# A change to a kernel

A Trainium2 kernel in raw Bass. Each change is traced through the code before it is run; then its result is given, and at the end why.

## The inputs

From the reference program:

~~~python
kernel_name = 'mk_seq_preln_d1_jaxref_r8_dd3721'
_drawn_inputs = setup_inputs
def setup_inputs(seed: int=0):
    np.random.seed(seed)
    _w = jnp.asarray
    def _L0_attn_setup():
        import jax, jax.numpy as jnp
        import numpy as np
        B, L, D_IN, D_OUT, H, WIN = (1, 256, 128, 128, 16, 64)
        D_H = D_OUT // H
        key = jax.random.key(seed)
        ks = jax.random.split(key, 5)
        s = 0.02
        return {'x': jax.random.normal(ks[0], (B, L, D_IN), dtype=jnp.float32), 'Wq': jax.random.normal(ks[1], (D_IN, D_OUT), dtype=jnp.float32) * s, 'Wk': jax.random.normal(ks[2], (D_IN, D_OUT), dtype=jnp.float32) * s, 'Wv': jax.random.normal(ks[3], (D_IN, D_OUT), dtype=jnp.float32) * s, 'Wo': jax.random.normal(ks[4], (D_OUT, D_IN), dtype=jnp.float32) * s}
    _L0_attn_in = _L0_attn_setup()
    def _L0_ffn_setup():
        import jax, jax.numpy as jnp
        import numpy as np
        TOP_K = 2
        CAPACITY_FACTOR = 1.0
        key = jax.random.key(seed)
        ks = jax.random.split(key, 4)
        sl, bs, hs, ffn, E = (256, 8, 128, 512, 8)
        x = jax.random.normal(ks[0], (sl, bs, hs), dtype=jnp.float32)
        w_router = jax.random.normal(ks[1], (hs, E), dtype=jnp.float32) * 0.02
        w1 = jax.random.normal(ks[2], (E, hs, ffn), dtype=jnp.float32) * 0.02
        w2 = jax.random.normal(ks[3], (E, ffn, hs), dtype=jnp.float32) * 0.02
        bias = jnp.zeros((1, 1, hs), dtype=jnp.float32)
        return {'x': x, 'w_router': w_router, 'w1': w1, 'w2': w2, 'bias': bias}
    _L0_ffn_in = _L0_ffn_setup()
    _d = {'L0_attn_x': _L0_attn_in['x'], 'L0_attn_Wq': _L0_attn_in['Wq'], 'L0_attn_Wk': _L0_attn_in['Wk'], 'L0_attn_Wv': _L0_attn_in['Wv'], 'L0_attn_Wo': _L0_attn_in['Wo'], 'L0_ffn_w_router': _L0_ffn_in['w_router'], 'L0_ffn_w1': _L0_ffn_in['w1'], 'L0_ffn_w2': _L0_ffn_in['w2'], 'L0_ffn_bias': _L0_ffn_in['bias']}
    _x0 = _d['L0_attn_x']
    _d['L0_attn_x'] = jax.random.normal(jax.random.fold_in(jax.random.key(seed), 1), (8, 1024, 128), dtype=_x0.dtype)
    del _x0
    return _d
def setup_inputs(seed=0):
    import zlib
    import numpy as np
    out = dict(_drawn_inputs(seed))
    spreads = {'L0_ffn_bias': (0.0, 0.1)}
    factors = {'L0_attn_Wq': 8.0,
     'L0_attn_Wk': 8.0,
     'L0_attn_Wv': 8.0,
     'L0_attn_Wo': 7.971,
     'L0_ffn_w_router': 5.303,
     'L0_ffn_w1': 4.756,
     'L0_ffn_w2': 4.689}
    for name, (base, spread) in spreads.items():
        noise = np.random.default_rng([zlib.crc32(name.encode()), seed]).standard_normal(out[name].shape)
        drawn = base * np.exp(spread * noise) if base else spread * noise
        out[name] = jnp.asarray(drawn.astype(out[name].dtype))
    for name, factor in factors.items():
        out[name] = (out[name] * factor).astype(out[name].dtype)
    return out
~~~

## The kernel

This version passes the check below. Parts that the changes do not touch are left out, as marked.

~~~python
import concourse.bass as bass
from concourse import mybir
from contextlib import ExitStack
F32 = mybir.dt.float32
F32R = mybir.dt.float32r
BF16 = mybir.dt.bfloat16
I32 = mybir.dt.int32
U32 = mybir.dt.uint32
ALU = mybir.AluOpType
ACT = mybir.ActivationFunctionType
AX = mybir.AxisListType
BATCH, SEQ, D = 8, 1024, 128
H, DH, WIN = 16, 8, 64
E, TOPK, F = 8, 2, 512
T = BATCH * SEQ
CAP = TOPK * T // E
P = 128
NTILE = T // P
TILES = SEQ // P
PAIRS = TILES // 2
NPAIR = NTILE // 2
BLK = WIN
# ... lines 23 to 25 left out
HALF = P // 2
UNIT = 2 * 512
STRIP = 32
ROW = D + E + 1
# ... lines 30 to 35 left out
START = 2
CHUNKS = SPP // 4
ADDED = 16 * 4 * CHUNKS // 2
LN_STEPS = 15
ROUTE_STEPS = 2 + 10 + 3 + 6
COUNTS_READ = 2 + 10 + 3 + 2
MASKS = 19
LATE = 25
def moe_block_kernel(nc, x, wq, wk, wv, wo, w_router, w1, w2, bias, out):
    ctx = ExitStack()
    with ctx:
        def sb(name, shape, dt=F32):
            return ctx.enter_context(nc.sbuf_tensor(name, shape, dt))
        def ps(name, shape):
            return ctx.enter_context(nc.psum_tensor(name, shape, F32))
        def sem(name):
            return ctx.enter_context(nc.semaphore(name))
# ... lines 53 to 57 left out
        wr_sb = sb("wr_sb", [P, E])
        bias_sb = sb("bias_sb", [P, D])
        ident = sb("ident", [P, P])
# ... lines 61 to 67 left out
        before = sb("before", [P, P], BF16)
        ones = sb("ones", [P, P], BF16)
# ... lines 70 to 72 left out
        x_sb = sb("x_sb", [P, NTILE, D])
        stats = sb("stats", [P, 2 * TILES, 6])
        mean = sb("mean", [P, 2 * TILES])
# ... lines 76 to 79 left out
        rs_y = sb("rs_y", [P, 2 * TILES])
        ln1 = sb("ln1", [P, 2, 2, TILES])
        ln2 = sb("ln2", [P, TILES])
        xn = sb("xn", [P, 2, 2, D])
# ... lines 84 to 98 left out
        xbias = sb("xbias", [P, 2, 2, D])
        rows_sb = sb("rows_sb", [P, TILES, ROW])
        xn2T = sb("xn2T", [P, 2, 4 * P])
# ... lines 102 to 105 left out
        r_t = sb("r_t", [P, TILES, E])
        r_oh = sb("r_oh", [P, 2, TILES, E])
        r_sel = sb("r_sel", [P, TILES + 1, E], BF16)
        r_pos = sb("r_pos", [P, TILES, E])
# ... lines 110 to 115 stand in the diff
            pass
        xg = sb("xg", [P, 2, SPP, ROW])
        w1_hl = sb("w1_hl", [P, 2, 2, F], F32R)
        xT_hl = sb("xT_hl", [P, 2, 2, 4 * P], F32R)
        y_sb = sb("y_sb", [P, 2, 4, D])
        hT = sb("hT", [P, 2, FC, 4 * P])
        sT_ps = ps("sT_ps", [P, 2, 2, 512])
        u_ps = ps("u_ps", [P, 512])
        o_ps = ps("o_ps", [P, 512])
        proj_ps = ps("proj_ps", [P, 512])
        tail_ps = ps("tail_ps", [P, 512])
        ATT, LOGITS, COUNTS, MAXIMA = 128, 256, 256, 384
        hidden_ps = [sT_ps[:, i // 2, i % 2, :] for i in range(FC)]
        slotsT_ps = u_ps[:, :]
        y_ps = [o_ps, proj_ps]
# ... lines 131 to 136 left out
        d_route = sem("d_route")
# ... lines 138 to 142 left out
        s_ln = sem("s_ln")
# ... lines 144 to 162 left out
        s_ctxT_sb = sem("s_ctxT_sb")
        s_att = sem("s_att")
        s_x2 = sem("s_x2")
        s_xbias = sem("s_xbias")
        s_out = sem("s_out")
        s_xn2 = sem("s_xn2")
        s_xn2T = sem("s_xn2T")
        s_xn2T_sb = sem("s_xn2T_sb")
        s_lg = sem("s_lg")
        s_lg_sb = sem("s_lg_sb")
        s_shift = sem("s_shift")
        s_rexp = sem("s_rexp")
        s_sel = sem("s_sel")
        s_pos = sem("s_pos")
        s_slot = sem("s_slot")
        s_send = sem("s_send")
# ... lines 179 to 181 left out
        s_scat = sem("s_scat")
        s_sent = sem("s_sent")
        ld_e = [sem(f"ld_e{i}") for i in range(2)]
        ld_g = [[sem(f"ld_g{i}_{c}") for c in range(CHUNKS)] for i in range(2)]
# ... lines 186 to 198 left out
        def _(sp):
            xr = x.rearrange("b (s p) d -> p (b s) d", p=P)
            sp.dma_start(x_sb[:, 0:16, :], xr[:, 0:16, :]).then_inc(ld_x[0], 16)
            for src, dst in ((wq, wq_sb), (wk, wk_sb), (wv, wv_sb)):
                sp.dma_start(dst[:, :], src).then_inc(ld_qkv, 16)
            sp.dma_start(wr_sb[:, :], w_router).then_inc(ld_w, 16)
# ... lines 205 to 209 left out
            sp.dma_start(bias_sb[:, :], bias.rearrange("a b d -> (a b) d").to_broadcast([P, D])).then_inc(ld_w, 16)
            sp.dma_start(x_sb[:, 16:NTILE, :], xr[:, 16:NTILE, :]).then_inc(ld_x[1], 16)
# ... lines 212 to 215 left out
            sp.dma_start(out[T:T + CAP, :].rearrange("(p j) w -> p j w", p=P),
                         empty_rows[:, :, 0:D]).then_inc(d_init, 16)
            out_tiles = out[0:T, :].rearrange("(t p) d -> p t d", p=P)
            def put_out(n):
                sp.wait_ge(s_xbias, n + 1)
                sp.dma_start(out_tiles[:, bass.ds(2 * n, 2), :],
                             xbias[:, bass.ds(n % 2, 1)].rearrange("p o s d -> p (o s) d")).then_inc(s_out, 16)
            def stage(g):
                sp.wait_ge(s_slot, g + 1)
                sp.dma_start(send_rows[:, :, :], rows_sb[:, :, :]).then_inc(s_send, 16)
            def load_weights(e, r):
                sp.dma_start(w1_sb[:, r:r + 1, :], w1_e[:, bass.ds(e, 1), :]).then_inc(ld_e[r], 16)
                sp.dma_start(w2_sb[:, r:r + 1, :, :], w2_e[:, bass.ds(e, 1)]).then_inc(ld_e[r], 16)
# ... lines 229 to 243 left out
            def load_slots(e, r):
                for c in range(CHUNKS):
                    sp.dma_start(xg[:, r:r + 1, 4 * c:4 * c + 4, :].rearrange("p o j w -> p o (j w)"),
                                 slots_e[:, bass.ds(e, 1), 4 * c * ROW:4 * (c + 1) * ROW]).then_inc(ld_g[r][c], 16)
            sp.wait_ge(s_out, 16 * NPAIR)
            sp.wait_ge(d_init, 16 * (E + 1))
            sp.wait_ge(s_scat, 16 * TOPK * NTILE)
            load_slots(0, 0)
            load_slots(1, 1)
            with sp.Fori(1, E // 2) as ee:
                for r in range(2):
                    sp.wait_ge(f_y, CHUNKS * (2 * ee - 1 + r))
                    sp.sem_inc(s_turn_sp, 1)
                    load_weights(2 * ee + r, r)
                    for i in range(2):
                        sp.wait_ge(f_add[i], ADDED * (2 * ee - 1 + r))
                        sp.sem_inc(s_turn_sp, 1)
                    load_slots(2 * ee + r, r)
        @block.gpsimd
        def _(pool):
            pool.memset(ident[:, :], 0.0).then_inc(c_pool, 1)
            pool.memset(headmask[:, :], float(DH) ** -0.5).then_inc(c_pool, 1)
            pool.memset(window[:, :, :], 0.0).then_inc(c_pool, 1)
            pool.memset(before[:, :], 1.0).then_inc(c_pool, 1)
            pool.wait_ge(c_pool, 4)
            pool.affine_select(out=ident[:, :], in_=ident[:, :], compare_op=ALU.not_equal, fill=1.0, base=0,
# ... lines 270 to 275 left out
            for half in range(2):
                rows = slice(half * BLK, half * BLK + BLK)
                pool.wait_ge(c_pool, 7 + 6 * half)
                for w in range(3):
                    if w == 0:
                        pool.memset(window[rows, w, 0:BLK], NEG).then_inc(c_pool, 1)
                    else:
                        pool.affine_select(out=window[rows, w, 0:BLK], in_=window[rows, w, 0:BLK],
                                           compare_op=ALU.is_gt, fill=NEG, base=0, pattern=[[1, BLK]],
                                           channel_multiplier=-1).then_inc(c_pool, 1)
                    pool.affine_select(out=window[rows, w, BLK:P], in_=window[rows, w, BLK:P],
# ... lines 287 to 289 left out
            def late_constants():
                pool.affine_select(out=before[:, :], in_=before[:, :], compare_op=ALU.is_gt, fill=0.0, base=0,
                                   pattern=[[1, P]], channel_multiplier=-1).then_inc(c_pool, 1)
                pool.memset(empty_rows[:, :, :], 0.0).then_inc(c_pool, 1)
                pool.iota(rows_sb[:, :, ROW - 1].bitcast(I32), pattern=[[P, TILES]], base=-SEQ,
                          channel_multiplier=1).then_inc(c_pool, 1)
                pool.iota(erank[:, :], pattern=[[-1, E]], base=E, channel_multiplier=0,
                          allow_small_or_imprecise_dtypes=True).then_inc(c_pool, 1)
                pool.iota(eslot[:, :], pattern=[[CAP, E]], base=0, channel_multiplier=0,
                          allow_small_or_imprecise_dtypes=True).then_inc(c_pool, 1)
# ... lines 300 to 315 stand in the diff
                    pool.wait_ge(s_out, 16 * n)
                pool.tensor_tensor(out=xbias[:, bass.ds(n % 2, 1)].rearrange("p o s d -> p (o s) d"),
                                   in0=x_sb[:, bass.ds(2 * n, 2), :],
                                   in1=bias_sb[:, :].unsqueeze(1).to_broadcast([P, 2, D]),
# ... lines 320 to 330 stand in the diff
                pool.wait_ge(s_scat, 16 * TOPK * TILES * (b - 1))
                pool.sem_inc(s_sent, 1)
            def slot(b, t, first=False, second=False):
                if t == 0 and b > 2:
                    sent(b - 1)
                for half in range(2):
                    pool.wait_ge(s_scoresT, 2 * (b * TILES + t) + half + 1)
                    if not (first or second):
# ... lines 339 to 344 stand in the diff
                slot(0, t, first=True)
            pool.wait_ge(d_init, 16 * (E + 1))
            for t in range(TILES):
                slot(1, t, second=True)
            for b in range(2, BATCH - 1):
                for t in range(TILES):
# ... lines 351 to 366 stand in the diff
                    pool.sem_inc(s_turn_pool, 1)
                    pool.wait_ge(d_init, 16 * (E + 1))
                    for k in range(4):
                        pool.indirect_dma_start(
                            out=out,
                            out_offset=bass.IndirectOffsetOnAxis(
                                ap=xg[:, r, 4 * c + k, ROW - 1:ROW].bitcast(U32), axis=0),
# ... lines 374 to 377 left out
                pool.sem_inc(s_turn_pool, 1)
                pool.wait_ge(f_add[1], ADDED * (2 * ee + r + 1))
                pool.sem_inc(f_added, 1)
            pool.wait_ge(s_out, 16 * NPAIR)
# ... lines 382 to 385 left out
        def _(act):
            def normed(n):
                b, p = n // PAIRS, n % PAIRS
                act.wait_ge(s_ln, 1 if b == 0 else max(b, 2))
                if n >= 2:
                    act.wait_ge(s_xnT, n - 1)
                for s in range(2):
                    last = nc.scalar.activation(xn[:, p % 2, s, :], x_sb[:, 2 * n + s, :], ACT.Identity,
                                                bias=ln1[:, b % 2, 0, 2 * p + s:2 * p + s + 1],
                                                scale=ln1[:, b % 2, 1, 2 * p + s:2 * p + s + 1])
                last.then_inc(s_xn, 1)
            def normed_again(b, h):
                act.wait_ge(s_ln, b + 2)
                act.wait_ge(s_send, START + 16 * (b - 1))
                for t in range(4 * h, 4 * h + 4):
                    last = nc.scalar.activation(rows_sb[:, t, 0:D], x_sb[:, (b - 1) * TILES + t, :], ACT.Identity,
                                                bias=ln2[:, t:t + 1], scale=rs_y[:, t:t + 1])
                last.then_inc(s_xn2, 1)
            def normed_T(n, p):
                act.wait_ge(s_xnT, n + 1)
                nc.scalar.copy(xnT[:, BLK + p * 2 * P:BLK + (p + 1) * 2 * P], proj_ps[:, 0:2 * P]).then_inc(s_xnT_sb, 1)
            def query_key(n, p):
# ... lines 408 to 410 left out
                for h in range(HQ):
                    nc.scalar.activation(qbd[:, p % 2, :, :, h, :].rearrange("p s b q -> p (s b) q"),
                                         proj_ps[:, 0:2 * P].rearrange("p (c q) -> p c q", q=BLK), ACT.Copy,
                                         scale=quadmask[:, h:h + 1])
                nc.scalar.copy(kT[:, BLK + p * 2 * P:BLK + (p + 1) * 2 * P],
                               proj_ps[:, 2 * P:4 * P]).then_inc(s_k_sb, 1)
            def values(n, p):
                act.wait_ge(s_v, n + 1)
                def put(out_rows, rows, ring, first, count, tile):
                    out_v = v_sb[out_rows, ring, first:first + 2 * count - 1:2, :, 0:2 * DH]
                    in_v = proj_ps[rows, tile * P:(tile + count) * P].rearrange("p (t j c) -> p t j c", t=count, c=2 * DH)
                    return nc.scalar.activation(out_v, in_v, ACT.Copy)
                low, high = slice(0, BLK), slice(BLK, P)
                put(slice(0, P), slice(0, P), p, 1, 2, 0)
# ... lines 425 to 431 left out
            def weighted_out(g):
                act.wait_ge(s_pv, 2 * g + 2)
                nc.scalar.copy(u_sb[:, :, :].rearrange("p i q -> p (i q)"), u_ps[:, :]).then_inc(s_u, 1)
# ... lines 435 to 443 stand in the diff
            def slot(b, t, first=False, last=False):
                g = b * TILES + t
                if t == 5 and not first:
                    normed_again_T(b, 0)
# ... lines 448 to 458 left out
                if t == 5 and not first:
                    normed_again_T(b, 1)
# ... lines 461 to 483 left out
            for b in range(1, BATCH - 1):
                for t in range(TILES):
                    slot(b, t)
            for t in range(TILES):
# ... lines 488 to 495 stand in the diff
                nc.scalar.activation(xT_hl[:, c % 2, 0, :], slotsT_ps, ACT.Copy).then_inc(f_xT_hi, 1)
            def experts(ee, last=False):
                for c in range(2 * CHUNKS):
# ... lines 499 to 509 left out
        def _(dve):
            class Chain:
                def __init__(self, done, base):
                    self.done, self.base, self.steps = done, base, 0
                def mark(self, instruction):
                    instruction.then_inc(self.done, 1)
                    self.steps += 1
                def wait(self):
                    dve.wait_ge(self.done, self.base + self.steps)
            def tile_stats(at, tile):
                return nc.vector.bn_stats(stats[:, at, :], x_sb[:, bass.ds(tile, 1), :].rearrange("p o d -> p (o d)"))
            def norms(chain, lo, hi, steps):
                m, v, y, a, d = mean[:, lo:hi], veps[:, lo:hi], rs_y[:, lo:hi], rs_a[:, lo:hi], diff[:, lo:hi]
                for step in steps:
                    chain.wait()
                    if step == 1:
                        nc.vector.tensor_tensor(out=m, in0=stats[:, lo:hi, 1], in1=stats[:, lo:hi, 4], op=ALU.add)
                        nc.vector.tensor_tensor(out=v, in0=stats[:, lo:hi, 2], in1=stats[:, lo:hi, 5], op=ALU.add)
                        chain.mark(nc.vector.tensor_tensor(out=d, in0=stats[:, lo:hi, 1], in1=stats[:, lo:hi, 4],
                                                           op=ALU.subtract))
                    elif step == 2:
                        nc.vector.tensor_scalar(m, m, 0.5, None, ALU.mult)
                        nc.vector.tensor_scalar(v, v, 1.0 / D, EPS, ALU.mult, ALU.add)
                        chain.mark(nc.vector.scalar_tensor_tensor(out=d, in0=d, scalar=0.25, in1=d,
                                                                  op0=ALU.mult, op1=ALU.mult))
                    elif step == 3:
                        chain.mark(nc.vector.tensor_tensor(out=v, in0=v, in1=d, op=ALU.add))
                    elif step == 4:
                        chain.mark(nc.vector.tensor_scalar(rs_i[:, lo:hi], v.bitcast(I32), 1, None,
                                                           ALU.logical_shift_right))
                    elif step == 5:
                        chain.mark(nc.vector.tensor_scalar(y.bitcast(I32), rs_i[:, lo:hi], -1.0, MAGIC, ALU.mult, ALU.add))
                    elif step % 3 == 0:
                        chain.mark(nc.vector.scalar_tensor_tensor(out=a, in0=y, scalar=-0.5, in1=y,
                                                                  op0=ALU.mult, op1=ALU.mult))
                    elif step % 3 == 1:
                        chain.mark(nc.vector.tensor_tensor(out=a, in0=a, in1=v, op=ALU.mult))
                    else:
                        chain.mark(nc.vector.scalar_tensor_tensor(out=y, in0=a, scalar=1.5, in1=y,
                                                                  op0=ALU.add, op1=ALU.mult))
            def keep_norms(chain, lo, seq):
                chain.wait()
# ... lines 552 to 554 left out
            def part_max(u):
                dve.wait_ge(s_fill, u + 1)
                nc.vector.tensor_reduce(kmax[:, u % 2, :], sT_ps[:, u % 2].rearrange("p b (c q) -> p (b c) q", q=32),
                                        AX.X, ALU.max, apply_transpose=True).then_inc(s_kmax, 1)
            def shifts(u):
                dve.wait_ge(s_maxT, u + 1)
                nc.vector.tensor_reduce(negmax[:, :], tail_ps[:, MAXIMA:MAXIMA + P].rearrange("p (k q) -> p q k", q=32),
                                        AX.X, ALU.max, negate=True).then_inc(s_negmax, 1)
# ... lines 563 to 565 left out
                nc.vector.scalar_tensor_tensor(out=negmax_hl[:, :], in0=negmax_hi[:, :], scalar=lowrow[:, 0:1],
                                               in1=negmax[:, :], op0=ALU.mult, op1=ALU.add).then_inc(d_hl, 1)
                dve.wait_ge(d_hl, u + 1)
                nc.vector.tensor_tensor(out=moving[:, u % 2, :, :],
                                        in0=negmax_hl[:, :].unsqueeze(1).to_broadcast([P, 16, 32]),
                                        in1=blocks[:, :, :],
                                        op=ALU.mult).then_inc(s_moving, 1)
# ... lines 573 to 584 left out
            def residual(g):
                dve.wait_ge(s_att, g + 1)
                t = x_sb[:, bass.ds(g, 1), :].rearrange("p o d -> p (o d)")
                nc.vector.tensor_tensor(out=t, in0=tail_ps[:, ATT:ATT + D], in1=t, op=ALU.add).then_inc(s_x2, 1)
            def logits(b):
                dve.wait_ge(s_lg, b)
                nc.vector.tensor_copy(logits_sb[:, :, :].rearrange("p t e -> p (t e)"),
                                      tail_ps[:, LOGITS:LOGITS + TILES * E]).then_inc(s_lg_sb, 1)
            def pick(chain, k, part):
                rank = erank[:, :].unsqueeze(1).to_broadcast([P, TILES, E])
                over_e = r_m[:, :].unsqueeze(2).to_broadcast([P, TILES, E])
                chain.wait()
# ... lines 597 to 613 left out
            def shift(chain, g, part):
                lg = logits_sb[:, :, :]
                if part == 0:
                    chain.mark(nc.vector.tensor_reduce(r_m[:, :], lg, AX.X, ALU.max))
                elif part == 1:
                    chain.wait()
                    chain.mark(nc.vector.tensor_tensor(out=r_sh[:, :, :], in0=lg,
                                                       in1=r_m[:, :].unsqueeze(2).to_broadcast([P, TILES, E]),
                                                       op=ALU.subtract))
                else:
                    chain.wait()
                    nc.vector.tensor_scalar(r_sh[:, :, :], r_sh[:, :, :], LOWEST, None, ALU.max).then_inc(s_shift, 1)
                    dve.wait_ge(s_shift, g + 1)
            def gates(chain, g, part):
                if part == 0:
                    chain.wait()
                    nc.vector.tensor_tensor(out=r_sel[:, 0:TILES, :], in0=r_oh[:, 0, :, :], in1=r_oh[:, 1, :, :],
                                            op=ALU.add).then_inc(s_sel, 1)
                elif part == 1:
                    ids = rows_sb[:, :, ROW - 1].bitcast(I32)
                    dve.wait_ge(s_send, START + 16 * g)
                    nc.vector.tensor_scalar(ids, ids, float(SEQ), None, ALU.add)
                    dve.wait_ge(s_rexp, g + 1)
                    chain.mark(nc.vector.tensor_reduce(r_m[:, :], r_ex[:, :, :], AX.X, ALU.add))
                elif part == 2:
                    chain.wait()
                    chain.mark(nc.vector.reciprocal(r_m[:, :], r_m[:, :]))
                else:
                    chain.wait()
                    chain.mark(nc.vector.tensor_tensor(out=rows_sb[:, :, D:D + E], in0=r_ex[:, :, :],
                                                       in1=r_m[:, :].unsqueeze(2).to_broadcast([P, TILES, E]),
                                                       op=ALU.mult))
# ... lines 646 to 652 stand in the diff
                    chain.wait()
                    chain.mark(nc.vector.tensor_tensor(out=r_cnt[:, :], in0=pos[:, TILES, :], in1=r_cnt[:, :],
                                                       op=ALU.add))
                    return
                chain.wait()
                if part == 1:
                    chain.mark(nc.vector.tensor_scalar(r_t[:, :, :], r_pos[:, :, :], float(CAP), float(1 << 20),
                                                       ALU.is_ge, ALU.mult))
                elif part == 2:
                    chain.mark(nc.vector.tensor_tensor(out=r_pos[:, :, :], in0=r_pos[:, :, :], in1=r_t[:, :, :], op=ALU.add))
                elif part == 3:
                    chain.mark(nc.vector.tensor_tensor(out=r_pos[:, :, :], in0=r_pos[:, :, :],
                                                       in1=eslot[:, :].unsqueeze(1).to_broadcast([P, TILES, E]), op=ALU.add))
                elif part == 4:
                    for k in range(2):
                        last = nc.vector.tensor_tensor(out=r_oh[:, k, :, :], in0=r_oh[:, k, :, :], in1=r_pos[:, :, :],
# ... lines 669 to 677 stand in the diff
            for i, free in enumerate((s_send, s_sent, f_added)):
                nc.vector.memset(scratch[:, i:i + 1], 0.0).then_inc(free, START)
            nc.vector.memset(scratch[:, 15:16], 0.0).then_inc(f_y_sb, 2)
            dve.wait_ge(ld_x[0], 16)
            for t in range(TILES):
                last = tile_stats(t, t)
            chain = Chain(d_ln, 0)
            chain.mark(last)
            norms(chain, 0, TILES, range(1, LN_STEPS))
            keep_norms(chain, 0, 0).then_inc(s_ln, 1)
            dve.wait_ge(c_pool, 7)
            nc.vector.tensor_reduce(quadmask[:, :], headmask[:, :].rearrange("p (g h) -> p h g", g=QUADS),
                                    AX.X, ALU.add)
            nc.vector.tensor_tensor(out=onehot[:, :], in0=ident[:, 0:BLK], in1=ident[:, BLK:P],
                                    op=ALU.add).then_inc(c_dve, 1)
            for b in range(2):
                half = slice(b * HALF, (b + 1) * HALF)
                nc.vector.tensor_reduce(groups[half, :], ident[half, half].rearrange("p (s h c) -> p h c s", s=2, h=2)[:, b, :, :],
                                        AX.X, ALU.max).then_inc(d_groups, 1)
            dve.wait_ge(d_groups, 2)
            nc.vector.tensor_copy(blocks[:, :, :], groups[:, :].unsqueeze(2).to_broadcast([P, 16, 32]))
            nc.vector.tensor_reduce(lowrow[:, :], ident[:, :].rearrange("p (b h c) -> p h b c", b=2, h=2)[:, 1, :, :], AX.XY,
                                    ALU.add, negate=True)
            nc.vector.memset(ones[:, :], 1.0)
            nc.vector.memset(ctx_sb[:, :, :, :], 0.0)
            nc.vector.tensor_tensor(out=fold[:, :], in0=ident[:, 0:BLK], in1=ident[:, BLK:P], op=ALU.add)
# ... lines 704 to 708 left out
            shifts(0)
            def gap(b, t, half, chain, first):
                g = b * TILES + t
# ... lines 712 to 718 stand in the diff
                        dve.wait_ge(ld_x[1], 16)
                    for i in range(4 * half, 4 * half + 4):
                        done = tile_stats(t * TILES + i, (1 + t) * TILES + i)
                    if t == 1 and half == 1:
                        chain.mark(done)
                elif t < 2 and half == 0 and b + 2 < BATCH:
                    tile_stats(TILES + 6 + t, (b + 2) * TILES + 6 + t)
                elif t >= 2 and half == 1 and b + 3 < BATCH:
                    tile_stats(TILES + t - 2, (b + 3) * TILES + t - 2)
            def fill(b, t, half, chain, route, old_route, first=False):
                ahead = b + 2 < BATCH
                hi = 2 * TILES if ahead else TILES
                if (t, half) == (2, 0):
                    if not first:
                        dve.wait_ge(s_xn2, 2 * (b - 1))
                    norms(chain, 0, hi, range(1, 4))
                if (t, half) == (2, 1):
                    norms(chain, 0, hi, range(4, 9))
                if (t, half) == (3, 0):
                    norms(chain, 0, hi, range(9, LN_STEPS))
# ... lines 739 to 741 left out
                    if ahead:
                        dve.wait_ge(s_xn, b * PAIRS + PAIRS)
                        done = keep_norms(chain, TILES, b)
                    if not first:
                        chain.wait()
                        done = nc.vector.scalar_tensor_tensor(out=ln2[:, :], in0=mean[:, 0:TILES], scalar=-1.0,
                                                              in1=rs_y[:, 0:TILES], op0=ALU.mult, op1=ALU.mult)
                    done.then_inc(s_ln, 1)
# ... lines 750 to 766 left out
                if b > 1 and (t, half) == (0, 0):
                    for part in range(1, 4):
                        positions(old_route, b - 2, part)
                if b > 1 and (t, half) == (0, 1):
                    for part in range(4, 6):
                        positions(old_route, b - 2, part)
            def slot(b, t, chain, route, old_route, first=False, last=False):
                g = b * TILES + t
                ahead = t + 1 < TILES or not last
# ... lines 776 to 781 left out
                if b > 1 and t == 0:
                    positions(old_route, b - 2, 0)
                shifts(2 * g + 1)
                fill(b, t, 0, chain, route, old_route, first)
                if ahead:
# ... lines 787 to 790 left out
                if ahead:
                    shifts(2 * g + 2)
                fill(b, t, 1, chain, route, old_route, first)
            def sequence(b, old_route, first=False, last=False):
                chain = Chain(d_ln, LN_STEPS * (b + 1))
# ... lines 796 to 802 stand in the diff
            for b in range(BATCH):
# ... lines 804 to 827 stand in the diff
                shift(route, BATCH - 1, part)
            for part in ("equal", "ranks", "first", "mark"):
                pick(route, 0, part)
            for part in ("others", "largest", "equal", "ranks", "first", "mark"):
                pick(route, 1, part)
            for part in range(4):
                gates(route, BATCH - 1, part)
            for part in range(6):
                positions(route, BATCH - 1, part)
            def split_weights(e, r):
                dve.wait_ge(ld_e[r], 16 * (e - r) + 32)
                dve.sem_inc(s_turn_dve, 1)
# ... lines 840 to 847 left out
            def gated(ee, q, c):
                r = c // CHUNKS
                dve.wait_ge(f_y, q + 1)
                if c < 2:
                    dve.wait_ge(f_added, START + 2 * ee)
                else:
                    dve.wait_ge(f_add[c % 2], 16 * 4 * (ee * CHUNKS + c // 2))
                gate = xg[:, r, (c % CHUNKS) * 4:(c % CHUNKS) * 4 + 4, bass.ds(D + 2 * ee + r, 1)]
                nc.vector.tensor_tensor(out=y_sb[:, c % 2, :, :],
                                        in0=y_ps[c % 2][:, :].rearrange("p (k d) -> p k d", k=4),
                                        in1=gate.to_broadcast([P, 4, D]), op=ALU.mult).then_inc(f_y_sb, 1)
# ... lines 859 to 880 left out
        def _(pe):
            mm = nc.tensor.matmul
# ... lines 883 to 887 left out
            def query_key(n, p):
# ... lines 889 to 891 left out
                mm(proj_ps[:, 2 * P:4 * P], wk_sb[:, :], pair, start=True, stop=True).then_inc(s_qk, 1)
# ... lines 893 to 897 left out
            def fill(t, gp):
                for b in range(2):
                    half = slice(b * HALF, (b + 1) * HALF)
# ... lines 901 to 908 left out
                for blk in range(2):
                    at = (2 * t + blk) * BLK
                    for b in range(2):
                        rows = slice(STRIP * (2 * gp + b), STRIP * (2 * gp + b + 1))
# ... lines 913 to 916 left out
            def maxima_T(u):
                pe.wait_ge(s_kmax, u + 1)
                for i in range(4):
                    last = mm(tail_ps[STRIP * i:STRIP * (i + 1), MAXIMA:MAXIMA + P], kmax[:, u % 2, :], ident[:, :],
                              start=True, stop=True)
                last.then_inc(s_maxT, 1)
            def shifted(u):
                pe.wait_ge(s_moving, u + 1)
                for b in range(2):
                    rows = slice(b * HALF, (b + 1) * HALF)
                    last = mm(sT_ps[:, u % 2, b, :], ones[rows, :], moving[rows, u % 2, :, :].rearrange("p c q -> p (c q)"),
                              start=False, stop=True, skip_group_check=True)
                last.then_inc(s_scoresT, 1)
            def weighted(t, gp):
                for blk in range(2):
                    for c in range(4):
                        b, p2 = c // 2, c % 2
                        last = mm(u_ps[STRIP * c:STRIP * (c + 1), (2 * blk + gp) * P:(2 * blk + gp + 1) * P],
# ... lines 935 to 938 left out
            def weighted_T(g):
                pe.wait_ge(s_u, g + 1)
                for i in range(4):
                    last = nc.tensor.transpose(o_ps[:, i * P:(i + 1) * P], u_sb[:, i, :], ident[:, :])
                last.then_inc(s_uT, 1)
            def context_T(g):
                pe.wait_ge(s_ctx, g + 1)
                for blk in range(2):
                    last = mm(tail_ps[:, blk * BLK:(blk + 1) * BLK], ctx_sb[:, blk, :, :].rearrange("p h c -> p (h c)"),
                              fold[:, :], start=True, stop=True)
                last.then_inc(s_ctxT, 1)
# ... lines 950 to 974 stand in the diff
                g = b * TILES + t
                ahead = t + 1 < TILES or not last
                done, left = not (first and t == 0), not (first and t < 2)
# ... lines 978 to 981 left out
                if left:
                    pe.wait_ge(s_ctxT_sb, g - 1)
                    if t == 6 and not first:
                        router(b, range(4, 8)).then_inc(s_lg, 1)
                    if t == 0 and b > 1:
                        counts(b - 2).then_inc(s_pos, 1)
# ... lines 988 to 995 left out
                if left:
                    pe.wait_ge(s_x2, g - 1)
                    if t == 6 and not first:
                        pe.wait_ge(s_lg_sb, b)
                    if t == 0 and b > 1:
                        pe.wait_ge(d_route, ROUTE_STEPS * (b - 2) + COUNTS_READ)
                maxima_T(2 * g + 1)
                pe.wait_ge(s_exp, 2 * g + 1)
                if ahead:
# ... lines 1005 to 1007 left out
                if t == 5 and not first:
                    pe.wait_ge(s_xn2T_sb, 2 * (b - 1) + 1)
                    normed_again_T(b, 1)
# ... lines 1011 to 1015 left out
                weighted(t, 0)
                if done:
                    if left:
                        pe.wait_ge(s_ctx, g - 1)
# ... lines 1020 to 1025 stand in the diff
                    n = b * PAIRS + (t + 1) // 2
                    if t < 5 or not last:
                        pe.wait_ge(s_k_sb, n + 2)
                    values(n, (t + 1) // 2 % PAIRS)
                if ahead:
                    pe.wait_ge(s_exp, 2 * g + 2)
                    fill((t + 1) % TILES, 1)
                if done:
                    if ahead:
                        pe.wait_ge(s_negmax, 2 * g + 3)
                    pe.wait_ge(s_ctx, g)
                    if t == 5 and not first:
                        router(b, range(0, 4))
                    context_T(g - 1)
                if t == 4 and not first:
                    normed_again_T(b, 0)
# ... lines 1042 to 1059 left out
            pe.wait_ge(c_pool, LATE)
            for b in range(1, BATCH):
                for t in range(TILES):
                    slot(b, t, last=(b == BATCH - 1))
# ... lines 1064 to 1070 stand in the diff
            pe.wait_ge(s_x2, NTILE - 1)
# ... lines 1072 to 1080 stand in the diff
            def slots_T(ee, c):
                pe.wait_ge(ld_g[c // CHUNKS][c % CHUNKS], 16 * ee + 16)
                for k in range(4):
                    last = nc.tensor.transpose(slotsT_ps[:, k * P:(k + 1) * P],
                                               xg[:, c // CHUNKS, (c % CHUNKS) * 4 + k, 0:D], ident[:, :])
                last.then_inc(f_xT, 1)
            def hidden(ee, c, first):
# ... lines 1088 to 1091 left out
                for f in range(FC):
                    if not (first and c == 0):
                        pe.wait_ge(f_gelu, (q - 1) * FC + f + 1)
                    for i, (a, b) in enumerate(PARTS):
                        last = mm(hidden_ps[f], w1_hl[:, r, a, f * P:(f + 1) * P], xT_hl[:, c % 2, b, :],
                                  start=(i == 0), stop=(i == 2))
                    last.then_inc(f_h, 1)
            def results(q, c):
# ... lines 1100 to 1102 left out
                for k in range(4):
                    for f in range(FC):
                        last = mm(y_ps[c % 2][:, k * D:(k + 1) * D], hT[:, c % 2, f, k * P:(k + 1) * P],
                                  w2_sb[:, r, f, :], start=(f == 0), stop=(f == FC - 1))
                last.then_inc(f_y, 1)
            def experts(ee, first=False, last=False):
# ... lines 1109 to 1116 left out
                        results(q - 1, c - 1)
                    elif not first:
                        results(q - 1, 2 * CHUNKS - 1)
                if last:
# ... lines 1121 to 1127 stand in the diff
                experts(ee)
            experts(E // 2 - 1, last=True)
_INS = ["L0_attn_x", "L0_attn_Wq", "L0_attn_Wk", "L0_attn_Wv", "L0_attn_Wo", "L0_ffn_w_router",
        "L0_ffn_w1", "L0_ffn_w2", "L0_ffn_bias"]
def kernel(**inputs):
# ... lines 1133 to 1142 left out
    out = nc.dram_tensor("out_0", (T + CAP, D), _mybir.dt.float32, kind="ExternalOutput").ap()
    moe_block_kernel(nc, *args, out)
    r = _run(nc, [arrays], core_ids=[0])
    return r.results[0]["out_0"][0:T].reshape(BATCH, SEQ, D)
~~~

## The check

Each version is built for the chip and then run in the instruction-level simulator with its race detector on. The run must end, and the outputs must be finite and agree with the reference within bounds. A version can fail by a data race, a semaphore race, a deadlock, NaN or inf, wrong values, a read of memory that it has not written, or a refusal by the build. The simulator fills memory that was never written with NaN and refuses most reads of bytes that still belong to an earlier tile.

## Change 1, to the kernel above

~~~diff
--- before.py
+++ after.py
@@ -110,6 +110,7 @@
         r_cnt = sb("r_cnt", [P, E])
         send_rows = sb("send_rows", [P, TILES, ROW])
         slot_id = sb("slot_id", [P, 2, TILES], I32)
+        slot_last = sb("slot_last", [P, 2, TILES], I32)
         w1_sb = sb("w1_sb", [P, 2, F])
         w2_sb = sb("w2_sb", [P, 2, FC, D])
         with nc.sbuf_tensor("empty_rows", [P, SPP, ROW], F32) as empty_rows:
@@ -300,16 +301,16 @@
                 pool.wait_ge(c_pool, LATE - 1)
                 pool.iota(empty_rows[:, :, ROW - 1].bitcast(I32), pattern=[[1, SPP]], base=T,
                           channel_multiplier=SPP).then_inc(c_pool, 1)
-            def send_tile(rows, j, k):
+            def send_tile(rows, j, k, slots=slot_id):
                 pool.indirect_dma_start(
                     out=slots_dram,
-                    out_offset=bass.IndirectOffsetOnAxis(ap=slot_id[:, k, j:j + 1].bitcast(U32), axis=0),
+                    out_offset=bass.IndirectOffsetOnAxis(ap=slots[:, k, j:j + 1].bitcast(U32), axis=0),
                     in_=rows[:, j, :],
                     in_offset=None, bounds_check=E * CAP - 1, oob_is_err=False).then_inc(s_scat, 16)
-            def send(rows, tiles):
-                for j in tiles:
+            def send(rows, slots):
+                for j in range(TILES):
                     for k in range(2):
-                        send_tile(rows, j, k)
+                        send_tile(rows, j, k, slots)
             def leave(n, early=False):
                 pool.wait_ge(s_x2, 2 * n + 2)
                 if not early:
@@ -320,11 +321,12 @@
                                    op=ALU.add).then_inc(s_xbias, 1)
             turns = [(t, half) for t in range(1, TILES) for half in range(2)][1:]
             turns = sorted(turns + [(3, 0), (5, 0), (7, 0)])
+            turns_last = [(t, half) for t in range(2, 6) for half in range(2) for _ in range(2)]
             def sends(b, t, half):
-                if (t, half) == turns[0]:
+                if (t, half) == (turns if b < BATCH - 1 else turns_last)[0]:
                     pool.wait_ge(s_send, START + 16 * (b - 1))
                     pool.sem_inc(s_turn_pool, 1)
-                for n, turn in enumerate(turns):
+                for n, turn in enumerate(turns if b < BATCH - 1 else turns_last):
                     if turn == (t, half):
                         send_tile(send_rows, n // 2, n % 2)
             def sent(b):
@@ -339,6 +341,8 @@
                         sends(b, t, half)
                     if t % 2 == 1 and half == 1 and not (first and t == 1):
                         leave(b * PAIRS + (t - 3) // 2, early=first and t < 5)
+                    if (b, t, half) == (BATCH - 1, 6, 0):
+                        sent(b)
             late_constants()
             pool.wait_ge(ld_w, 16 * 18)
             for t in range(TILES):
@@ -351,16 +355,13 @@
                     slot(b, t)
             for t in range(TILES):
                 slot(BATCH - 1, t)
-            sent(BATCH - 1)
-            leave(NPAIR - 1)
             pool.wait_ge(s_send, START + 16 * (BATCH - 1))
             pool.sem_inc(s_turn_pool, 1)
-            send(send_rows, range(TILES))
-            pool.wait_ge(s_scat, 16 * TOPK * TILES * (BATCH - 1))
-            pool.sem_inc(s_sent, 1)
+            send(send_rows, slot_id)
+            leave(NPAIR - 1)
             pool.wait_ge(s_slot, BATCH)
             pool.sem_inc(s_turn_pool, 1)
-            send(rows_sb, range(TILES))
+            send(rows_sb, slot_last)
             def add_results(ee, r):
                 for c in range(CHUNKS):
                     pool.wait_ge(f_y_sb, 2 + (2 * ee + r) * CHUNKS + c + 1)
@@ -435,9 +436,21 @@
             def context_T(g):
                 act.wait_ge(s_ctxT, g + 1)
                 nc.scalar.copy(ctxT[:, :], tail_ps[:, 0:P]).then_inc(s_ctxT_sb, 1)
-            def normed_again_T(b, h, bank=o_ps):
+            def normed_again_T(b, h):
                 act.wait_ge(s_xn2T, 2 * (b - 1) + h + 1)
-                nc.scalar.copy(xn2T[:, h, :], bank[:, :]).then_inc(s_xn2T_sb, 1)
+                nc.scalar.copy(xn2T[:, h, :], o_ps[:, :]).then_inc(s_xn2T_sb, 1)
+            def normed_last():
+                act.wait_ge(s_ln, BATCH + 2)
+                act.wait_ge(s_send, START + 16 * (BATCH - 1))
+                for t in range(6):
+                    last = nc.scalar.activation(rows_sb[:, t, 0:D], x_sb[:, (BATCH - 1) * TILES + t, :], ACT.Identity,
+                                                bias=ln2[:, t:t + 1], scale=rs_y[:, t:t + 1])
+                    if t in (3, 5):
+                        last.then_inc(s_xn2, 1)
+            def normed_last_T(part, tiles, bank):
+                act.wait_ge(s_xn2T, 2 * (BATCH - 1) + part + 1)
+                cols = slice(tiles[0] % 4 * P, (tiles[-1] % 4 + 1) * P)
+                nc.scalar.copy(xn2T[:, tiles[0] // 4, cols], bank[:, cols]).then_inc(s_xn2T_sb, 1)
             def gate_exps(g):
                 act.wait_ge(s_shift, g + 1)
                 nc.scalar.activation(r_ex[:, :, :], r_sh[:, :, :], ACT.Exp).then_inc(s_rexp, 1)
@@ -488,8 +501,10 @@
                 slot(BATCH - 1, t, last=True)
             weighted_out(NTILE - 1)
             context_T(NTILE - 1)
-            normed_again_T(BATCH, 0, proj_ps)
-            normed_again_T(BATCH, 1)
+            normed_last()
+            normed_last_T(0, range(0, 4), proj_ps)
+            normed_last_T(1, range(4, 6), o_ps)
+            normed_last_T(2, range(6, 8), u_ps)
             gate_exps(BATCH - 1)
             def slots_hi(q, c):
                 act.wait_ge(f_xT, q + 1)
@@ -646,7 +661,7 @@
             def positions(chain, g, part):
                 if part == 0:
                     dve.wait_ge(s_pos, g + 1)
-                    pos = tail_ps[:, COUNTS:COUNTS + (TILES + 1) * E].rearrange("p (t e) -> p t e", e=E)
+                    pos = (proj_ps if g == BATCH - 2 else tail_ps)[:, COUNTS:COUNTS + (TILES + 1) * E].rearrange("p (t e) -> p t e", e=E)
                     chain.mark(nc.vector.tensor_tensor(out=r_pos[:, :, :], in0=pos[:, 0:TILES, :],
                                                        in1=r_cnt[:, :].unsqueeze(1).to_broadcast([P, TILES, E]),
                                                        op=ALU.add))
@@ -669,9 +684,11 @@
                                                        op=ALU.mult)
                     chain.mark(last)
                 else:
-                    dve.wait_ge(s_sent, START + g)
+                    slots = slot_id if g < BATCH - 1 else slot_last
+                    if g < BATCH - 1:
+                        dve.wait_ge(s_sent, START + g)
                     for k in range(2):
-                        last = nc.vector.tensor_reduce(slot_id[:, k, :], r_oh[:, k, :, :], AX.X, ALU.max)
+                        last = nc.vector.tensor_reduce(slots[:, k, :], r_oh[:, k, :, :], AX.X, ALU.max)
                     last.then_inc(s_slot, 1)
             nc.vector.memset(kT[:, 0:BLK], 0.0)
             nc.vector.memset(xnT[:, 0:BLK], 0.0)
@@ -712,7 +729,7 @@
                 if half == 1 and not (first and t < 2):
                     dve.wait_ge(s_x2, g - 1)
                     done = tile_stats((t - 2) % TILES, g - 2)
-                    if t == 1:
+                    if t == 1 or g == NTILE - 1:
                         chain.mark(done)
                 if first and t < 2:
                     if t == 1 and half == 0:
@@ -796,7 +813,7 @@
                 route = Chain(d_route, ROUTE_STEPS * (b - 1))
                 for t in range(TILES):
                     slot(b, t, chain, route, old_route, first, last)
-                assert chain.steps == LN_STEPS
+                assert chain.steps == LN_STEPS + (b == BATCH - 1)
                 assert old_route is None or old_route.steps == ROUTE_STEPS
                 return None if first else route
             old_route = None
@@ -804,24 +821,29 @@
                 old_route = sequence(b, old_route, first=(b == 0), last=(b == BATCH - 1))
             chain = Chain(d_ln, LN_STEPS * (BATCH + 1))
             route = Chain(d_route, ROUTE_STEPS * (BATCH - 1))
+            for part in range(6):
+                positions(old_route, BATCH - 2, part)
+            chain.steps = 1
+            norms(chain, 0, 6, range(1, 3))
             residual(NTILE - 2)
+            norms(chain, 0, 6, range(3, 5))
             normalise(NTILE - 1)
             dve.wait_ge(s_x2, NTILE - 1)
-            tile_stats(TILES - 2, NTILE - 2)
+            tile_stats(6, NTILE - 2)
+            norms(chain, 0, 6, range(5, LN_STEPS))
+            chain.wait()
+            nc.vector.scalar_tensor_tensor(out=ln2[:, 0:6], in0=mean[:, 0:6], scalar=-1.0, in1=rs_y[:, 0:6],
+                                           op0=ALU.mult, op1=ALU.mult).then_inc(s_ln, 1)
             residual(NTILE - 1)
-            for part in range(6):
-                positions(old_route, BATCH - 2, part)
             dve.wait_ge(s_x2, NTILE)
-            chain.mark(tile_stats(TILES - 1, NTILE - 1))
-            dve.wait_ge(s_xn2, 2 * (BATCH - 1))
-            norms(chain, 0, TILES, range(1, LN_STEPS))
+            chain.mark(tile_stats(7, NTILE - 1))
+            norms(chain, 6, TILES, range(1, LN_STEPS))
             chain.wait()
             dve.wait_ge(s_send, START + 16 * (BATCH - 1))
-            for t in range(TILES):
+            for t in range(6, TILES):
                 last = nc.vector.tensor_scalar(rows_sb[:, t, 0:D], x_sb[:, NTILE - TILES + t, :], mean[:, t:t + 1],
                                                rs_y[:, t:t + 1], ALU.subtract, ALU.mult)
-                if t % 4 == 3:
-                    last.then_inc(s_xn2, 1)
+            last.then_inc(s_xn2, 1)
             logits(BATCH)
             dve.wait_ge(s_lg_sb, BATCH)
             for part in range(3):
@@ -950,25 +972,36 @@
             def project(g):
                 last = mm(tail_ps[:, ATT:ATT + D], ctxT[:, :], wo_sb[:, :], start=True, stop=True)
                 last.then_inc(s_att, 1)
-            def normed_again_T(b, h, bank=o_ps):
+            def normed_again_T(b, h):
                 pe.wait_ge(s_xn2, 2 * (b - 1) + h + 1)
                 for i in range(4):
-                    last = nc.tensor.transpose(bank[:, i * P:(i + 1) * P], rows_sb[:, 4 * h + i, 0:D],
+                    last = nc.tensor.transpose(o_ps[:, i * P:(i + 1) * P], rows_sb[:, 4 * h + i, 0:D],
                                                ident[:, :])
                 last.then_inc(s_xn2T, 1)
+            def normed_last_T(part, tiles, bank):
+                pe.wait_ge(s_xn2, 2 * (BATCH - 1) + part + 1)
+                for i in tiles:
+                    last = nc.tensor.transpose(bank[:, i % 4 * P:(i % 4 + 1) * P], rows_sb[:, i, 0:D], ident[:, :])
+                last.then_inc(s_xn2T, 1)
+            def router_last(part, tiles):
+                pe.wait_ge(s_xn2T_sb, 2 * (BATCH - 1) + part + 1)
+                for i in tiles:
+                    last = mm(tail_ps[:, LOGITS + i * E:LOGITS + (i + 1) * E], xn2T[:, i // 4, (i % 4) * P:(i % 4 + 1) * P],
+                              wr_sb[:, :], start=True, stop=True)
+                return last
             def router(b, tiles):
                 pe.wait_ge(s_xn2T_sb, 2 * (b - 1) + 1 + max(tiles) // 4)
                 for i in tiles:
                     last = mm(tail_ps[:, LOGITS + i * E:LOGITS + (i + 1) * E], xn2T[:, i // 4, (i % 4) * P:(i % 4 + 1) * P],
                               wr_sb[:, :], start=True, stop=True)
                 return last
-            def counts(g):
+            def counts(g, bank=tail_ps):
                 pe.wait_ge(s_sel, g + 1)
                 sel = r_sel[:, :, :].rearrange("p t e -> p (t e)")
                 W = (TILES + 1) * E
-                mm(tail_ps[:, COUNTS:COUNTS + W], before[:, :], sel, start=True, stop=False)
+                mm(bank[:, COUNTS:COUNTS + W], before[:, :], sel, start=True, stop=False)
                 for back in range(1, TILES + 1):
-                    last = mm(tail_ps[:, COUNTS + back * E:COUNTS + W], ones[:, :], sel[:, 0:W - back * E],
+                    last = mm(bank[:, COUNTS + back * E:COUNTS + W], ones[:, :], sel[:, 0:W - back * E],
                               start=False, stop=(back == TILES))
                 return last
             def slot(b, t, first=False, last=False):
@@ -1020,6 +1053,8 @@
                     if t == 5 and not first:
                         pe.wait_ge(s_xn2T_sb, 2 * b)
                     weighted_T(g - 1)
+                if not ahead:
+                    counts(b - 1, proj_ps).then_inc(s_pos, 1)
                 if ahead:
                     maxima_T(2 * g + 2)
                 if t % 2 == 1 and (t < 7 or not last):
@@ -1064,7 +1099,6 @@
             pe.wait_ge(s_exp, 2 * NTILE)
             weighted(TILES - 1, 1)
             pe.wait_ge(s_ctxT_sb, NTILE - 1)
-            counts(BATCH - 2).then_inc(s_pos, 1)
             project(NTILE - 2)
             pe.wait_ge(s_ctx, NTILE - 1)
             weighted_T(NTILE - 1)
@@ -1072,9 +1106,13 @@
             context_T(NTILE - 1)
             pe.wait_ge(s_ctxT_sb, NTILE)
             project(NTILE - 1)
-            normed_again_T(BATCH, 0, proj_ps)
-            normed_again_T(BATCH, 1)
-            router(BATCH, range(TILES)).then_inc(s_lg, 1)
+            pe.wait_ge(d_route, ROUTE_STEPS * (BATCH - 2) + COUNTS_READ)
+            normed_last_T(0, range(0, 4), proj_ps)
+            normed_last_T(1, range(4, 6), o_ps)
+            router_last(0, range(0, 4))
+            router_last(1, range(4, 6))
+            normed_last_T(2, range(6, 8), u_ps)
+            router_last(2, range(6, 8)).then_inc(s_lg, 1)
             pe.wait_ge(s_lg_sb, BATCH)
             counts(BATCH - 1).then_inc(s_pos, 1)
             PARTS = ((0, 0), (0, 1), (1, 0))
@@ -1121,7 +1159,7 @@
                     results(E * CHUNKS - 1, 2 * CHUNKS - 1)
             pe.wait_ge(s_u, NTILE)
             pe.wait_ge(s_exp, 2 * NTILE)
-            pe.wait_ge(s_xn2T_sb, 2 * BATCH)
+            pe.wait_ge(s_xn2T_sb, 2 * (BATCH - 1) + 3)
             slots_T(0, 0)
             experts(0, first=True)
             with pe.Fori(1, E // 2 - 1) as ee:
~~~

### Trace

1. The diff, hunk by hunk.
 - SBUF: adds `slot_last` [P,2,TILES] I32, 64 bytes per partition.
 - Pool: `send_tile`/`send` take a slot buffer; `turns_last` schedules the sends of sequence 5 while b = 7; `sent(b)` is called at (7,6,0); the tail sends sequence 6 from `send_rows`/`slot_id` and sequence 7 from `rows_sb`/`slot_last`.
 - Act: `normed_last` writes `rows_sb` tiles 0..5; `normed_last_T` copies proj_ps, o_ps, u_ps to `xn2T`.
 - DVE: `positions` for g = 6 reads proj_ps; slots for g = 7 go to `slot_last` without the `s_sent` wait; an extra mark at g = 63; the tail is reordered into norms 0..6 and 6..8.
 - PE: `counts(6)` goes to proj_ps in the last slot; three-part transposes and router; the final wait becomes `2*(BATCH-1)+3`.

2. Pool sends. `turns` has 13 + 3 = 16 entries; `turns_last` has t = 2..5, two halves, twice each = 16 entries, indices 0..15, so tiles 0..7 and k 0,1. `sends(b,...)` at b = 7 waits `s_send >= START+16*6` = 98, that is six stages, g = 0..5. `stage(5)` follows `s_slot >= 6`. Does the added `sent(7)` at (7,6,0) suit? `sent(b)` waits `s_scat >= 16*2*8*(b-1)` = 256*6, all sends of sequences 0..5, then increments `s_sent`. All were issued by (5,1). The old `sent(BATCH-1)` stood after the loop with the same argument; the old second increment after sequence 6 is gone. The `s_sent` total: `sent(b-1)` at t = 0 for b = 3..7 gives 5 (arguments 2..6), plus sent(7) gives 6. DVE waits `START+g`: g = 6 needs 8 = 2+6. Enough. g = 7 no longer waits. The count closes.

3. Who needs what at g = 6, part 5? `slot_id` may be overwritten once sequence 5's sends complete; sent(7) covers this. Pool at (7,6,0) waits `s_scoresT` for slot 62, which PE reaches with DVE still in sequence 7, not in the tail. Then Pool issues `leave` at t = 7 half 1: b*PAIRS+2 = 30, needing s_x2 >= 62. `residual(61)` runs in slot 63. No circle: DVE's tail `positions` part 5 waits only on Pool finishing 6,0.

4. Does `leave(NPAIR-1)` after `send(send_rows, slot_id)` matter? The sends of sequence 6 wait `s_send >= 2+16*7` = 114, hence SP `stage(6)`, hence `s_slot >= 7`, from DVE's tail `positions(6)`, which precedes `residual(62)`. SP's order of `put_out` and `stage` is in left-out lines: if SP waits `put_out(31)` (s_xbias 32) before `stage(6)`, Pool would block. The old code ran `leave(31)` first, then awaited stage(6); the old DVE ran residual(62), residual(63), then positions(6). If SP did put_out(31) first, Pool now waits for stage(6), SP waits for leave(31): a deadlock. The deciding lines (229 to 243) are left out. The old `stage(6)` was followed by `s_send >= 114` on DVE before the rows were written, in both orders. That question stays on unseen lines, so the verdict does not rest on it.

5. The first `positions(6)` part 0: waits `s_pos >= 7`. PE's `counts(6, proj_ps)` in slot 63 waits `s_sel >= 7`, from `gates(6, 0)` in DVE's sequence 7 fill, whose position is left out but within sequence slots. The old PE counts came after weighted(7,1); if gates part 0 fell in the last slot's half 1, after `shifts`, could PE stall it? PE's placement is after `weighted(t,0)` and `weighted_T(62)`, with s_exp 2g+1 already met. For the last slot half 1, `ahead` is false, so DVE does not need a later maximum from PE; `fill(b,7,1)` needs route results. Residual there needs s_att of g-2, project(61), issued earlier in slot 63. `normalise(62)` in half 1 would need s_pv/s_uT of 62: `weighted_T(62)` precedes counts. Closes.

6. proj_ps bank in slot 63. Previous user: `values` of the last pair at t = 5 (`t < 7 or not last`), read by Act `put`. Does PE order the new `counts` write after Act's read of proj_ps? `values(31)` is issued at t = 5; increments s_v; Act's `values` then increments a value semaphore (left out), and PE's `weighted(6, ...)` needs v_sb of that sequence's later tiles, so a wait on it is needed before weighted in slots 6 or 7. Tile 7's values come from n = 31, issued at t = 5 with (t+1)//2 = 3. `weighted(7,0)` is before `counts` in PE order and must await those values (wait in lines 1011 to 1015). Act is strict FIFO too, and the `s_exp >= 2g+1` wait covers an exp that Act issues in slot 63, after the copy. So the reads have finished.

7. The counts range: 256..256+72 = 328 columns, one bank, `start=True` then accumulation with no other group between. DVE reads proj_ps in part 0 (both `pos` uses, `[:,TILES,:]` included under its own step). PE's next proj_ps write is `normed_last_T(0)`, after `d_route >= ROUTE_STEPS*6 + COUNTS_READ` = 21*6+17. Is 17 past the read? gates part 1,2,3 mark 3; picks 12; positions part 0 has the r_pos mark and the r_cnt mark = 2; total 17 = 2+10+3+2. The wait covers both reads. tail_ps no longer holds counts(6), so project(62) at columns 128..256 needs no such wait.

8. tail_ps collisions. Logits of the last sequence use 256..320 from `router_last`. DVE's residual(63) reads tail_ps ATT. The PE writes to tail_ps begin after `s_xn2T_sb >= 15`, which follows s_xn2 >= 15. Who raises s_xn2? Act `normed_last` at t = 3, after `s_ln >= 10`, set by DVE's ln2 op, which precedes `residual(NTILE-1)` on DVE! So `router_last(0)` can write tail_ps columns 256.. while residual(63) reads columns 128..256 of the same bank. PE order: project(63), then `normed_last_T(0)` needs s_xn2 >= 15, `normed_last_T(1)` needs 16, then `router_last(0)`, `router_last(1)` need s_xn2T_sb 15 and 16; only then `normed_last_T(2)` waits s_xn2 >= 17, raised by DVE after residual(63). Is there any wait between project(63) and router_last(0) on `s_x2 >= 64`? The printed lines show `s_x2 >= NTILE-1`, context_T, `s_ctxT_sb >= 64`, project(63), `d_route`, none on s_x2 = 64. In the old code `s_xn2` 15 came after residual(63) on DVE, so the order was implied; the change removed it.

9. Could another chain order it? `residual(63)` waits `s_att >= 64`, raised by project(63). It is issued on DVE after the ln2 op. Act's normed_last starts after ln2 completion, its own `context_T(63)` copy and `s_send >= 114`, then runs six activations, the first four before PE transposes. No line carries residual(63)'s completion to PE before router_last(0). In time the residual would probably finish first: Act needs six activations plus a copy before the router. An ordering detector does not go by time, however. The skill on PSUM says two engines on one bank × quadrant need a semaphore, whatever the columns. `router_last` uses columns 256..304, residual 128..256: disjoint bytes, same 2 KiB bank.

10. How strict is the conflict? `first_mm` clears bits only, so values stand if they do not overlap in time. A detector of unordered bank access reports it; one that looks only at overlapping times or bytes may not. In time order: project(63) raises s_att; if DVE has been idle on ln2 already, residual starts immediately and ends in about 0.3 µs. The router follows at least Act's context copy being already done, then transposes and copies; if Act's six activations had run earlier (its FIFO puts them after context_T(63)), they take about 6 × 0.3 µs and still follow s_ctxT_sb. So in simulated time no overlap is likely.

11. Remaining places. `rows_sb` 0..5 by Act wait `s_send >= 114`; DVE's ids and gates wait the same. `ids` column ROW-1 and tiles 6..7 by DVE are disjoint. `xn2T`: earlier router reads at t = 6 ended before. u_ps part 2: last reader is Act `weighted_out(63)`, before which s_xn2T_sb orders it. o_ps: uT(63) read by DVE in `normalise(63)`, and context_T waits s_ctx. proj_ps then rows fine. s_xn2 total 17 and s_xn2T_sb 17 match the final wait 17. Chain base: the mark at g = 63 makes LN 16, `LN_STEPS*9` + 1 matches `chain.steps = 1`; step 14 ends norms(0..6) at +15, the mark of tile 7 is +16, and the second norms follow. Stats slot 5 is covered by that g = 63 mark, tile 61. Mean/veps of 0..6 in norms start after the `chain.wait`; `rs_y` of 6..8 is disjoint from Act's reads. The earlier norms of sequence 6 wrote ln2/rs_y, read by Act `normed_again(7)`; the removed `s_xn2 >= 14` wait guarded these. Does another line? The new norms step 5 writes rs_y; `positions(6)` waits s_pos in PE's slot 63, and PE's slot 5, 6 waited s_xn2T_sb 13, 14, following s_xn2 14. Closed.

12. Weighing: counters, chains and moved banks close. One fault on the printed lines stands: `router_last(0)` in tail_ps is unordered with `residual(NTILE-1)` reading the same bank, because `s_ln` now precedes that residual. The forecast is a data race of the PSUM bank kind, with unseen SP order as a smaller risk of a hang.

Verdict before the run: it fails with a data race (chance of passing: 35 in 100).

### Result

The version failed with a data race.

~~~text
PsumBankConflict: PSUM bank conflict (core 0): PE WRITE(tail_ps) and the earlier DVE READ(tail_ps) both use PSUM bank 7, partitions 0-31, and nothing orders them: the earlier instruction is DVE instruction #1442 and engine PE is only synchronized with DVE instructions through #1441.
Prior Instruction I-5328 : DVE TensorTensor wait:S[s_att]>=64 out=[dt.float32@x_sb_set+8064:[[8192, 128], [1, 128]]] in=[dt.float32@tail_ps_set+128:[[512, 128], [1, 128]], dt.float32@x_sb_set+8064:[[8192, 128], [1, 128]]] op=AluOpType.add  update:S[s_x2]++1
Current Instruction I-10345 :  PE Matmult wait:S[s_xn2T_sb]>=15 out=[dt.float32@tail_ps_set+256:[[512, 128], [1, 8]]] in=[dt.float32@wr_sb_set:[[8, 128], [1, 8]], dt.float32@xn2T_set:[[1024, 128], [1, 128]]] start_tensor_calc=True stop_tensor_calc=True tile_size=(128, 128) tile_position=(0, 0) 
~~~

## Trying a fix

Step 8 found this fault: I-5328 is DVE's `residual(NTILE - 1)` (`s_att>=64`, tail_ps+128), and I-10345 is PE's first `router_last(0)` matmul (`s_xn2T_sb>=15`, tail_ps+256), both on bank 7. The repair must make PE wait for the increment to `s_x2` 64.

~~~diff
--- before.py
+++ after.py
@@ -1110,4 +1110,5 @@
             normed_last_T(0, range(0, 4), proj_ps)
             normed_last_T(1, range(4, 6), o_ps)
+            pe.wait_ge(s_x2, NTILE)
             router_last(0, range(0, 4))
             router_last(1, range(4, 6))
~~~

I-5328 itself raises `s_x2` to 64, so the wait orders its read before all three router parts. It needs only `project(NTILE - 1)`, which PE issued earlier, so no circle forms. The SP worry of step 4 fades: PE passed `s_xn2T_sb>=15`, which needs `s_send` 114 and so `stage(6)`, without `leave(31)`. The count 64 is the total of `s_x2`. A hidden later fault in the reordered tail is the remaining risk. Chance of passing: 87 in 100.

The patched version failed with a semaphore race.

~~~text
SemaphoreRace: DVE (I-5366) increments semaphore 138:s_xn2 from 16 to 17 and is not ordered after PE (I-10337)'s wait for it >= 15, which can be met by Activation (I-2341) (incremented it to 15) and also by this update: on hardware the wait may pass after either.
~~~

### A second try, on top of the first

The first try's bank fault is no longer reported; what shows now is a second fault that it hid. Change 1 split the increments of `s_xn2` in the tail: `normed_last` on Activation raises it to 15 and 16, and I-5366, DVE's `last.then_inc(s_xn2, 1)` after tiles 6 and 7, raises it to 17. That add carries only DVE's own chain and `s_send` 114, so nothing orders it after Activation's increments or after PE's wait I-10337 for 15 in `normed_last_T(0)`. It could stand in for one of them, and PE would transpose unwritten rows. Part 1's wait for 16 has the same gap. DVE must wait for 16 before its last increment: an increment ordered after those that a wait counted is safe, so one wait covers both parts.

~~~diff
--- before.py
+++ after.py
@@ -841,4 +841,5 @@
             chain.wait()
             dve.wait_ge(s_send, START + 16 * (BATCH - 1))
+            dve.wait_ge(s_xn2, 2 * (BATCH - 1) + 2)
             for t in range(6, TILES):
                 last = nc.vector.tensor_scalar(rows_sb[:, t, 0:D], x_sb[:, NTILE - TILES + t, :], mean[:, t:t + 1],
~~~

The two Activation increments make 14 into 16, so the wait can be met only by them, and 17 then comes last for PE. Activation needs `s_ln` 10, `s_send` 114 and its own earlier copies, all fed by DVE work ahead of the new wait, so no circle appears. `s_xn2T`, `s_xn2T_sb`, `s_x2` and `s_ln` have one incrementing engine each on the printed lines. The routing after this point has not been shown clean. Chance of passing: 88 in 100.

The patched version passed the check.

The run confirms both patches together, not each alone, and no chip ran them. The last patch cures the `s_xn2` race. It orders a little more than the race needs: tile 6 on DVE also waits for Activation's six tiles, though only tile 7 carries the increment.

The first forecast's "needs only `project(NTILE - 1)`" is false: earlier DVE work precedes the residual too. "carries only DVE's own chain and `s_send` 114" is false too: DVE's earlier waits, among them those for `s_att` and `s_pos`, also come before that increment, but none of them orders it after the two Activation increments or PE's wait. "unwritten rows" would be stale ones.

## Why change 1 failed

The deciding rule comes from the message and agrees with the Trainium skill's page on PSUM: engines must be kept apart by bank and quadrant, not by address. Before the change, DVE raised `s_xn2` to 15 only after `residual(NTILE - 1)`, which protected that read. DVE alone raised it to 15 and 16 in the tail, so no second engine's increment could stand in. That is the second rule: an increment that a wait does not count, and that could stand in for one it counts, must be ordered after the wait or after the increments it counts.

On a chip an overlap raises `PSUM_COLLISION` and mostly spoils the read. Six activations and a copy lie between ln2 and that router matmul, so overlap is likely rare; harm is not settled (not run).

The trace in hindsight. The forecast was right for the first fault. Step 8 decided it.

Step 7's "picks 12" is false: ten `pick` parts are listed, and `shift` makes the other two marks; the total of 17 holds. Step 12's "counters, chains and moved banks close" is false for `s_xn2`, as the second run showed: the trace checked its total of 17, not the order between the two engines' increments.

Steps 9 and 10 guess timing. Step 4's hang rests on left-out lines; the patched version keeps the printed order of those sends, so its pass removes that doubt. Steps 5 and 6 lean on left-out lines too.

To carry over. When a tail is reordered so that a semaphore fires earlier on an engine, list the later instructions of that engine whose completion it used to imply, and check each PSUM bank they touch against the engine now released. When its increments are split between two engines, check the order between them as well as the total.
